# A change to a kernel

A Trainium2 kernel in raw Bass. Each change is traced through the code before it is run; then its result is given, and at the end why.

## The inputs

The reference program's inputs, by name, type and shape:

~~~text
L0_attn_hidden_states: float32 [32, 256, 128]
L0_attn_Wq: float32 [128, 128]
L0_attn_bq: float32 [128]
L0_attn_Wk: float32 [128, 128]
L0_attn_bk: float32 [128]
L0_attn_Wv: float32 [128, 128]
L0_attn_bv: float32 [128]
L0_attn_rel_bias: float32 [32, 16]
L0_ffn_w_up: float32 [512, 128]
L0_ffn_w_down: float32 [128, 512]
L1_attn_w_attn: float32 [128, 384]
L1_attn_b_attn: float32 [384]
L1_attn_w_proj: float32 [128, 128]
L1_attn_b_proj: float32 [128]
L1_ffn_Wr: float32 [128, 8]
L1_ffn_W1: float32 [8, 128, 512]
L1_ffn_b1: float32 [8, 512]
L1_ffn_W2: float32 [8, 512, 128]
L1_ffn_b2: float32 [8, 128]
L2_attn_W_in: float32 [512, 128]
L2_attn_conv_w: float32 [256, 1, 4]
L2_attn_conv_b: float32 [256]
L2_attn_W_x: float32 [96, 256]
L2_attn_W_dt: float32 [256, 64]
L2_attn_b_dt: float32 [256]
L2_attn_log_A: float32 [256, 16]
L2_attn_D_param: float32 [256]
L2_attn_W_out: float32 [128, 256]
L2_attn_ln_w: float32 [128]
L2_attn_ln_b: float32 [128]
L2_ffn_router_weight: float32 [32, 128]
L2_ffn_e_score_bias: float32 [32]
L2_ffn_gate_up_proj: float32 [32, 128, 128]
L2_ffn_down_proj: float32 [32, 128, 64]
L2_ffn_shared_gate_w: float32 [128, 128]
L2_ffn_shared_up_w: float32 [128, 128]
L2_ffn_shared_down_w: float32 [128, 128]
L3_attn_Wz: float32 [128, 128]
L3_attn_bz: float32 [128]
L3_attn_Wh: float32 [128, 128]
L3_attn_bh: float32 [128]
L3_attn_swish_beta: float32 []
L3_attn_ln_gamma: float32 [128]
L3_attn_ln_beta: float32 [128]
L3_ffn_U1: float32 [128, 32]
L3_ffn_V1: float32 [32, 512]
L3_ffn_b1: float32 [512]
L3_ffn_U2: float32 [512, 32]
L3_ffn_V2: float32 [32, 128]
L3_ffn_b2: float32 [128]
~~~

## The kernel

This version passes the check below. Parts that the changes do not touch are left out, as marked.

~~~python
import math
from contextlib import ExitStack
import numpy as np
import concourse.bass as bass
from concourse import mybir
F32 = mybir.dt.float32
BF16 = mybir.dt.bfloat16
HOST_BF16 = mybir.dt.np(BF16)
ALU = mybir.AluOpType
ACT = mybir.ActivationFunctionType
AX = mybir.AxisListType
P = 128
B, S, D = 32, 256, 128
TILES = B * S // P
# ... lines 15 to 17 left out
def wait(eng, sem, value):
    if not isinstance(value, int) or value > 0:
        eng.wait_ge(sem, value)
# ... lines 21 to 105 left out
def attention(nc, res, name, w, causal, held):
# ... lines 107 to 113 left out
    with ExitStack() as ctx:
# ... lines 115 to 124 left out
        rest = sc.sb("rest", [P, 2 * S])
        parts = sc.sb("parts", [P, 2, NPART, S], BF16)
        Qp, Kp, V = held["Qp"], held["Kp"], held["V"]
        Mx = [sc.sb(f"Mx{i}", [P, TB, H]) for i in range(2)]
        mparts = [sc.sb(f"mparts{i}", [P, TB, P // H, H], BF16) for i in range(2)]
        mrow = [sc.sb(f"mrow{i}", [2 * H, S], BF16) for i in range(2)]
        probs = sc.sb("Pr", [P, NP, 2 * S])
        Pr = [probs[:, i] for i in range(NP)]
        osb = [sc.sb(f"osb{i}", [P, S]) for i in range(2)]
        rc = [sc.sb(f"rc{i}", [P, TB, 4]) for i in range(2)]
        prod = [sc.sb(f"prod{i}", [P, TB, 4, DH]) for i in range(2)]
        Sx = [sc.ps(f"Sx{i}", [P, 2 * S]) for i in range(2)]
        SA = [sc.ps(f"SA{i}", [P, 2 * S]) for i in range(2)]
        SB = sc.ps("SB", [P, 2 * S])
        O = [sc.ps(f"O{i}", [P, 2 * S]) for i in range(2)]
        OT = [O[i][:, S:2 * S] for i in range(2)]
        TURN = sc.ps("TURN", [P, 2 * S])
        mps = TURN[:, 0:P].bitcast(BF16)
        if causal:
            y = [sc.sb(f"y{i}", [P, TB, D]) for i in range(2)]
            yT = sc.sb("yT", [P, S])
            brest = sc.sb("brest", [1, P])
            bpart = [sc.sb(f"bpart{i}", [1, P], BF16) for i in range(NPART)]
            bparts, onesb = sc.sb("bparts", [NPART, P], BF16), sc.sb("onesb", [NPART, P], BF16)
        else:
            near_q, near_k = (sc.sb(n, [NPART * 32, H, 64], BF16) for n in ("near_q", "near_k"))
            fold = sc.sb("fold", [NPART * 32, 32], BF16)
            tmp, dif, var, nvar = (sc.sb(n, [P, TILES]) for n in ("tmp", "dif", "var", "nvar"))
            share, total, thr = sc.sb("share", [P, 512]), sc.sb("total", [P, 2]), sc.sb("thr", [P, 2, 2])
            above, below = sc.sb("above", [P, 2, 512]), sc.sb("below", [P, 2, 512])
        SEMS = ("w v_zero cleared k_cleared ones consts late_consts xn_ready xn_used xt_ready qk_mm qk_ev first_part v_mm v_ready seq split_done written packed "
                "mx_mm red_done mseq mp_ready mt_mm mrow_ready mpacked sa_mm sb_mm ea_done eb_done pv_done "
                "o_ev ot_mm cseq fin rseq yt_mm yt_ev pr_mm pr_done bsplit bplaced "
                "idents norm_step var_ready root_ready tern_loaded abs_done shares_mm thr_ready tern").split()
        s = {n: sc.sem(n) for n in SEMS}
        LATE = 4
        def slot(b, j):
            return (b + 2, j - LATE) if j >= LATE else (b + 1, j + 8 - LATE)
        SLOTS = 2 * NPART + 2
        packing = [nc.dram_tensor(f"{name}_packing{i}", [SLOTS, DH, H, S], BF16, kind="Internal").ap()
                   for i in range(2)]
        ROWS3 = NPART * DH
        ident, identb = res["ident"], res["identb"]
        weights = (held["wu"], held["wd"])
        if causal:
            w_in, W_ALL = held["second_loaded"], 16 * len(held["second"])
        else:
            loads = [(wqkv[:], w["wqkv"]), (bqk[:], w["bqk"]), (bv[:], w["bv"]), (fold[:], w["fold"])]
            w_in, W_ALL = s["w"], 16 * len(loads)
            x_in = [sc.sem(f"x_in{i}") for i in range(TILES // FIRST)]
            x_rows = w["x"].rearrange("b (t p) d -> p (b t) d", p=P)
            bias = BiasSetup(nc, sc, w, near_q, near_k, [Sx[0], Sx[1]], probs)
        def pair(bank, wd):
            return bank[:, 0:2 * wd].rearrange("p (u q) -> p u q", u=2)
        with nc.Block() as block:
            @block.sync
            def _(sp):
                def part_of_x(i):
                    t = slice(i * FIRST, (i + 1) * FIRST)
                    sp.dma_start(x[:, t], x_rows[:, t]).then_inc(x_in[i], 16)
                def constants(k, sem):
                    sp.wait_ge(s["k_cleared"], k + 1)
                    sp.dma_start(Kp[k][MROW:MROW + 2], w["krows"][0:2]).then_inc(sem, 16)
                    sp.dma_start(Kp[k][CROW:CROW + CROWS], w["krows"][2:2 + CROWS]).then_inc(sem, 16)
                    sp.wait_ge(s["cleared"], k + 1)
                    sp.wait_ge(bias.stored, 16)
                    for i in range(NPART):
                        sp.dma_start(Qp[k][CROW + 8 * i:CROW + 8 * i + 8], bias.steps[i]).then_inc(sem, 16)
                if causal:
                    for k in range(BUF):
                        sp.dma_start(Qp[k][CROW:CROW + CROWS], w["zrows"]).then_inc(s["consts"], 16)
                else:
                    part_of_x(0)
                    for dst, src in loads:
                        sp.dma_start(dst, src).then_inc(s["w"], 16)
                    for i in range(1, TILES // FIRST):
                        part_of_x(i)
                    for dst, n in zip(weights, ("up", "down")):
                        sp.dma_start(dst[:], w[n]).then_inc(s["tern_loaded"], 16)
                def step(b, k, a, x_, m, c, p):
                    if a:
                        kb = (k + 3) % BUF
                        dram = packing[kb % 2]
                        if not causal and b == -3:
                            bias.store(sp)
                        if not causal and b <= 0:
                            sp.wait_ge(s["cleared"], kb + 1)
                            sp.wait_ge(s["k_cleared"], kb + 1)
                        if causal and b == -1:
                            sp.wait_ge(s["bsplit"], 5)
                            for i in range(NPART):
                                sp.dma_start(bparts[i:i + 1], bpart[i][:]).then_inc(s["bplaced"], 16)
                        wait(sp, s["split_done"], b + 4)
                        sp.dma_start(dram[0:2 * NPART].rearrange("n e h q -> (e h) n q"),
                                     parts[:].rearrange("p c i q -> p (c i) q")).then_inc(s["written"], 16)
                        sp.dma_start(dram[2 * NPART:SLOTS].rearrange("n e h q -> (e h) n q"),
                                     parts[:, 1, 0:2, :]).then_inc(s["written"], 16)
                        if not causal and b == -3:
                            bias.place(sp)
                            constants(0, s["consts"])
                        wait(sp, s["written"], 32 * (b + 4))
                        if m:
                            wait(sp, s["mpacked"], 16 * (b + 2))
                        for j in range(3):
                            r = slice(j * ROWS3, (j + 1) * ROWS3)
                            sp.dma_start(Qp[kb][r], dram[0:NPART].rearrange("n e h q -> (n e) h q"))\
                                .then_inc(s["packed"], 16)
                            sp.dma_start(Kp[kb][r], dram[NPART + j:2 * NPART + j].rearrange("n e h q -> (n e) h q"))\
                                .then_inc(s["packed"], 16)
                    if not causal and b == -3:
                        constants(1, s["consts"])
                    if not causal and b == -2:
                        constants(2, s["late_consts"])
                        constants(3, s["late_consts"])
                    if not causal and b == 4:
                        for n, t in held["second"].items():
                            sp.dma_start(t[:], held["sources"][n]).then_inc(held["second_loaded"], 16)
                run_steps(sp, step)
            @block.gpsimd
            def _(g):
                def clear():
                    for k in range(BUF):
                        nc.gpsimd.memset(Kp[k][64:128].rearrange("p h q -> p (h q)").bitcast(F32), 0.0)\
                            .then_inc(s["k_cleared"], 1)
                        g.wait_ge(s["k_cleared"], k + 1)
                        nc.gpsimd.memset(V[k][:], 0.0).then_inc(s["v_zero"], 1)
                        g.wait_ge(s["v_zero"], k + 1)
                        nc.gpsimd.memset(V[k][:, :, :, DH:DH + 1], 1.0).then_inc(s["ones"], 1)
                        g.wait_ge(s["ones"], k + 1)
# ... lines 254 to 273 left out
                def step(b, k, a, x_, m, c, p):
# ... lines 275 to 279 left out
                    wait(g, s["written"], 32 * bb)
                    wait(g, s["first_part"], bb + 1)
                    q2, r2 = (t[:].rearrange("p (c q) -> p c q", c=2) for t in (qk32, rest))
                    for out in (r2, parts[:, :, 1, :]):
                        nc.gpsimd.tensor_tensor(out, q2, parts[:, :, 0, :], ALU.subtract).then_inc(s["seq"], 1)
                    wait(g, s["seq"], 2 * bb + 2)
                    wait(g, s["packed"], 6 * 16 * bb)
                    wait(g, s["pv_done"], 16 * b)
                    nc.gpsimd.tensor_tensor(parts[:, :, 2, :], r2, parts[:, :, 1, :], ALU.subtract)\
                        .then_inc(s["split_done"], 1)
                run_steps(g, step)
            @block.scalar
            def _(act):
# ... lines 293 to 313 left out
                def project(bb):
                    wait(act, s["xn_used"], bb + 1)
                    wait(act, s["v_mm"], bb)
                    nc.scalar.activation(xnT[:], TURN[:, 0:S], ACT.Copy).then_inc(s["xt_ready"], 1)
                def split(bb):
                    wait(act, s["qk_mm"], bb + 1)
                    wait(act, s["split_done"], bb)
                    wait(act, s["written"], 32 * bb)
                    nc.scalar.activation(qk32[:, 0:S], TURN[:, 0:S], ACT.Identity, bias=bqs[:], scale=scale)\
                        .then_inc(s["qk_ev"], 1)
                    nc.scalar.activation(qk32[:, S:2 * S], TURN[:, S:2 * S], ACT.Identity, bias=bqk[:, 1:2])\
                        .then_inc(s["qk_ev"], 1)
                    wait(act, s["qk_ev"], 2 * bb + 2)
                    nc.scalar.activation(parts[:, :, 0, :], qk32[:].rearrange("p (c q) -> p c q", c=2), ACT.Copy)\
                        .then_inc(s["first_part"], 1)
# ... lines 329 to 332 left out
                def step(b, k, a, x_, m, c, p):
                    for j in range(8):
# ... lines 335 to 343 left out
                        if m and j == LATE + 1:
# ... lines 345 to 369 left out
            def _(v):
                def clear_Q(k):
                    nc.vector.memset(Qp[k][64:128].rearrange("p h q -> p (h q)").bitcast(F32), 0.0)\
                        .then_inc(s["cleared"], 1)
# ... lines 374 to 412 left out
                if not causal:
                    nc.vector.memset(res["ones"][:], 1.0)
# ... lines 415 to 444 left out
                def step(b, k, a, x_, m, c, p):
                    if a:
                        bb = b + 3
                        wait(v, s["xn_used"], bb - 1)
                        for t in range(TB):
                            nc.vector.tensor_scalar(xn[(k + 3) % 2][:, t], x[:, TB * bb + t],
                                                    mean[:, bass.ds(TB * bb + t, 1)],
                                                    rstd[:, bass.ds(TB * bb + t, 1)],
                                                    ALU.subtract, ALU.mult).then_inc(s["xn_ready"], 1)
                    if not causal and b == -3:
                        bias.split(v)
                        v.wait_ge(s["ones"], BUF)
# ... lines 457 to 465 left out
                    for j in range(8):
                        bb, jj = slot(b, j)
                        if (x_ if j >= LATE else m):
                            for t in range(TB):
                                wait(v, s["mx_mm"], W * (16 * bb + (2 * jj + t + 1)))
                                wd = P * (t + 1) if causal else S
                                nc.vector.tensor_reduce(
                                    Mx[(k + 2 - (j < LATE)) % 2][:, t, 2 * jj:2 * jj + 2],
                                    Sx[t][:, 0:2 * wd].rearrange("p (h q) -> p h q", h=2), AX.X, ALU.max
                                ).then_inc(s["red_done"], 1)
                        if m and j == LATE - 1:
# ... lines 477 to 485 left out
                        if a and j == 5:
                            bb = b + 3
                            wait(v, s["v_mm"], bb + 1)
                            wait(v, s["pv_done"], 16 * (bb - 3))
                            for t in range(TB):
                                nc.vector.tensor_tensor(
                                    V[(k + 3) % BUF][:, t, :, 0:DH],
                                    TURN[:, t * P:t * P + P].rearrange("p (h e) -> p h e", h=H),
                                    bv[:].rearrange("p (h e) -> p h e", h=H), ALU.add).then_inc(s["v_ready"], 1)
# ... lines 495 to 504 left out
            def _(pe):
# ... lines 506 to 523 left out
                def maxima_bias(j):
                    for t in range(TB):
                        both = pair(Sx[t], S)
                        for r in range(4):
                            q0 = t * P + 32 * r
                            lo = max(q0 - 32, 0)
                            nc.tensor.matmul(both[32 * r:32 * r + 32, :, lo:q0 + 32], fold[:],
                                             near_q[:, 2 * j:2 * j + 2, lo - q0 + 32:64],
                                             start=False, stop=True).then_inc(s["mx_mm"], 1)
# ... lines 533 to 564 left out
                    wait(pe, s["eb_done"], 8 * b + 2 * c + 2)
                    for i in range(4):
                        h, r = 4 * c + i, 32 * i
                        nc.tensor.matmul(O[c % 2][r:r + 32, 0:S], V[k][:, 0, h, :], Pr[h % NP][:, 0:S],
                                         start=True, stop=False)
                    for i in range(4):
                        h, r = 4 * c + i, 32 * i
                        nc.tensor.matmul(O[c % 2][r:r + 32, S - K1Q:S], V[k][:, 1, h, :],
                                         Pr[h % NP][:, K0Q:K0Q + K1Q], start=False, stop=True)\
                            .then_inc(s["pv_done"], 1)
                def turn(b, c):
                    wait(pe, s["o_ev"], 4 * b + c + 1)
                    for t in range(TB):
                        last = nc.tensor.transpose(OT[c % 2][:, t * P:t * P + P], osb[c % 2][:, t * P:t * P + P], ident[:])
                    last.then_inc(s["ot_mm"], 1)
                uses = {"T": (3, "xt_ready", 1), "K": (3, "qk_ev", 2), "Y": (-1, "yt_ev", 1),
                        "M": (1, "mrow_ready", 1), "V": (3, "v_ready", 2), "R": (-1, "pr_done", 1)}
                order = [u for u in uses if causal or u not in "YR"]
                def claim(use, b):
                    at = order.index(use)
                    for n, u in enumerate(order):
                        off, sem, times = uses[u]
                        done = b + off + (1 if n < at else 0)
                        wait(pe, s[sem], times * max(0, min(done, B)) + (1 if u == "R" else 0))
                def first_waits(b, j):
                    if b == -2 and j == 0:
                        pe.wait_ge(s["abs_done"], 2)
# ... lines 592 to 601 stand in the diff
                    bb = b + 3
                    if not causal and b == 0:
                        pe.wait_ge(bias.placed_k, NPART * 16)
                    if c:
                        wait(pe, s["mpacked"], 16 * (b + 1))
                        wait(pe, s["v_ready"], 2 * (b + 1))
                    for j in range(8):
                        if c:
                            if j == 0:
                                scores_near(b, k, 0)
                            if j < 7:
                                scores_near(b, k, j + 1)
                            scores_far(b, k, j)
                        if not causal:
                            first_waits(b, j)
                            if x_ and j == LATE:
# ... lines 618 to 631 stand in the diff
                            for t in range(TB):
                                last = nc.tensor.transpose(
                                    mps[:, t * P:t * P + P],
                                    mparts[(k + 1) % 2][:, t].rearrange("p i h -> p (i h)"), identb[:])
                            last.then_inc(s["mt_mm"], 1)
                        if causal and p and j == 4:
                            wait(pe, s["cseq"], 3 * 4 * b)
                            claim("Y", b)
                            for t in range(TB):
                                last = nc.tensor.transpose(TURN[:, t * P:t * P + P], y[(k + 1) % 2][:, t], ident[:])
                            last.then_inc(s["yt_mm"], 1)
                        if causal and p and j == 7:
                            wait(pe, s["yt_ev"], b)
                            wait(pe, s["bplaced"], NPART * 16)
                            claim("R", b)
                            for t in range(TB):
                                nc.tensor.matmul(TURN[:, t * P:t * P + P], yT[:, t * P:t * P + P], wproj[:],
                                                 start=True, stop=False)
                                last = nc.tensor.matmul(TURN[:, t * P:t * P + P], onesb[:], bparts[:],
                                                        start=False, stop=True)
                            last.then_inc(s["pr_mm"], 1)
                        if causal and b == -2 and j == LATE:
                            pe.wait_ge(s["consts"], BUF * 16)
                        if causal and x_ and j == LATE:
                            wait(pe, s["packed"], 6 * 16 * (b + 3))
                        if causal and (x_ if j >= LATE else m):
                            maxima(slot(b, j)[0], (k + 2 - (j < LATE)) % BUF, slot(b, j)[1])
                        if a and j == 5:
# ... lines 660 to 663 left out
                            last.then_inc(s["v_mm"], 1)
# ... lines 665 to 668 left out
                        if a and j == 0:
                            wait(pe, s["xn_ready"], 2 * bb + 2)
# ... lines 671 to 673 left out
                            last.then_inc(s["xn_used"], 1)
                        if a and j == 1:
                            wait(pe, s["xt_ready"], bb + 1)
# ... lines 677 to 680 left out
                            last.then_inc(s["qk_mm"], 1)
# ... lines 682 to 689 left out
class BiasSetup:
    def __init__(self, nc, sc, w, near_q, near_k, banks, scratch):
        self.nc, self.w, self.near_q, self.near_k = nc, w, near_q, near_k
        self.NPART, self.N = NPART, N = 3, 768
# ... lines 694 to 699 left out
        (self.loaded, self.made, self.got, self.seq, self.stored, self.placed_q, self.placed_k) = (
            sc.sem("bias_" + n) for n in "loaded made got seq stored placed_q placed_k".split())
# ... lines 702 to 705 left out
    def store(self, sp):
        sp.wait_ge(self.seq, 5)
        sp.dma_start(self.lines.rearrange("i h n -> h i n"), self.lparts[:]).then_inc(self.stored, 16)
    def place(self, eng):
        N = self.N
# ... lines 711 to 723 left out
    def split(self, v):
        line, lrest, lparts, seq = self.line, self.lrest, self.lparts, self.seq
        vector = self.nc.vector
        v.wait_ge(self.got, 2)
        vector.tensor_copy(lparts[:, 0], line).then_inc(seq, 1)
        v.wait_ge(seq, 1)
        vector.tensor_tensor(lrest, line, lparts[:, 0], ALU.subtract).then_inc(seq, 1)
        v.wait_ge(seq, 2)
        vector.tensor_copy(lparts[:, 1], lrest).then_inc(seq, 1)
        v.wait_ge(seq, 3)
        vector.tensor_tensor(line, lrest, lparts[:, 1], ALU.subtract).then_inc(seq, 1)
        v.wait_ge(seq, 4)
        vector.tensor_copy(lparts[:, 2], line).then_inc(seq, 1)
# ... lines 737 to 739 left out
def attention_constants():
    bf = HOST_BF16
# ... lines 742 to 748 left out
    krows = np.zeros((2 + 24, H, S), bf)
# ... lines 750 to 752 left out
    keep = np.tril(np.ones((P, P), bool))
    maskq = np.where(keep, 0.0, -1e30).astype(bf)
    return {"hot": hot, "krows": krows, "zrows": np.zeros((24, H, S), bf), "maskq": maskq, "maskk": np.ascontiguousarray(maskq.T),
            "ident": np.eye(P, dtype=np.float32), "identb": np.eye(P, dtype=bf),
            "fold": np.ascontiguousarray(np.tile(np.eye(32, dtype=bf)[::-1], (3, 1)))}
# ... lines 758 to 764 left out
def ternary_ffn(nc, res, name):
    x, ident = res["x"], res["ident"]
    C = 4
    norm_factors(nc, res, name + "n", then="rms")
    with ExitStack() as ctx:
# ... lines 770 to 779 left out
        U = [sc.ps(f"U{i}", [P, GT]) for i in range(3)]
        OUT = [sc.ps(f"OUT{i}", [P, G, D]) for i in range(2)]
        SS = sc.ps("SS", [P, 512])
        xn_ready, xn_used, xt_ready, up_mm, gelu, sq_done, ss_mm, ms_ready, rms_ready, inv_ready, down_mm, added, half_ready, summed = (
            sc.sem(n) for n in "xn_ready xn_used xt_ready up_mm gelu sq_done ss_mm ms_ready rms_ready inv_ready down_mm added half_ready summed".split())
        block = ctx.enter_context(nc.Block())
        @block.vector
        def _(v):
            nc.vector.memset(half[:], 0.5).then_inc(half_ready, 1)
            def step(g, k, on):
# ... lines 790 to 800 left out
                if on(3):
                    wait(v, xn_used, g + 2)
                    normed(nc, v, res, xn[(k + 1) % 2], g + 3, res["rstd2"], xn_ready)
# ... lines 804 to 828 left out
        def _(act):
            def step(g, k, on):
                if on(2):
                    wait(act, xn_used, g + 3)
                    wait(act, up_mm, C * (g + 1))
                    nc.scalar.activation(xnT[k][:], T[:], ACT.Copy).then_inc(xt_ready, 1)
                if on(1):
                    wait(act, sq_done, C * g)
                    wait(act, down_mm, g)
                    for c in range(C):
                        n = C * (g + 1) + c
                        wait(act, up_mm, n + 1)
                        nc.scalar.activation(hT[(k + 1) % 2][:, c], U[(C * (k + 1) + c) % 2][:],
# ... lines 842 to 844 left out
        def _(pe):
            def step(g, k, on):
                if on(2):
                    wait(pe, xn_ready, G * (g + 3))
                    wait(pe, xt_ready, g + 2)
                    for t in range(G):
                        last = nc.tensor.transpose(T[:, t * P:t * P + P], xn[k][:, t], ident[:])
                    last.then_inc(xn_used, 1)
                if on(1):
                    wait(pe, xt_ready, g + 2)
                    for c in range(C):
                        n = C * (g + 1) + c
                        wait(pe, gelu, n - 1)
                        nc.tensor.matmul(U[(C * (k + 1) + c) % 2][:], wu[:, c], xnT[(k + 1) % 2][:],
                                         start=True, stop=True).then_inc(up_mm, 1)
                if on(0):
                    wait(pe, summed, 2 * g + 2)
                    wait(pe, ms_ready, g)
                    for t in range(G):
                        last = nc.tensor.matmul(SS[:, t:t + 1], ssum[:, t * P:t * P + P], res["ones"][:, 0:1],
# ... lines 865 to 877 left out
    def load(sp, only=None):
# ... lines 879 to 898 left out
def lowrank_ffn(nc, res, name, out):
    x, ident = res["x"], res["ident"]
    C, R = 4, 32
# ... lines 902 to 904 left out
    with ExitStack() as ctx:
# ... lines 906 to 911 left out
        U = [sc.ps(f"U{c}", [P, GT]) for c in range(C)]
        OUT = sc.ps("OUT", [P, G, D])
        xn_ready, xn_used, xt_ready, p_mm, p_ready, up_mm, gelu, q_mm, q_ready, out_mm, raised, added, stored = (
            sc.sem(n) for n in "xn_ready xn_used xt_ready p_mm p_ready up_mm gelu q_mm q_ready out_mm raised added stored".split())
# ... lines 916 to 924 left out
        def _(q):
            q.wait_ge(loaded, LOADS)
            for g in range(GROUPS):
                q.wait_ge(xn_ready, G * (g + 1))
# ... lines 929 to 931 left out
        def _(v):
            def step(g, k, on):
                if on(4):
                    wait(v, xn_used, g + 3)
                    normed(nc, v, res, xn[k], g + 4, res["rstd"], xn_ready)
# ... lines 937 to 951 left out
        def _(act):
            act.wait_ge(loaded, LOADS)
            def step(g, k, on):
                if on(2):
                    wait(act, xn_used, g + 3)
                    wait(act, p_mm, g + 2)
                    nc.scalar.activation(xnT[:], T[:], ACT.Copy).then_inc(xt_ready, 1)
                if on(1):
                    wait(act, up_mm, g + 2)
                    wait(act, q_mm, g)
                    for c in range(C):
                        nc.scalar.activation(hT[(k + 1) % 2][:, c], U[c][:], ACT.Gelu_apprx_tanh,
# ... lines 964 to 966 left out
        def _(pe):
            pe.wait_ge(loaded, LOADS)
            def step(g, k, on):
                if on(1):
                    wait(pe, p_ready, g + 2)
                    wait(pe, gelu, C * (g + 1))
                    for c in range(C):
                        r = slice(R * c, R * c + R)
                        last = nc.tensor.matmul(U[c][:], v1[r, :], pT[r, :], start=True, stop=True)
# ... lines 976 to 988 left out
                if on(2):
                    wait(pe, xt_ready, g + 3)
                    wait(pe, p_ready, g + 2)
                    nc.tensor.matmul(PP[:], u1[:], xnT[:], start=True, stop=True).then_inc(p_mm, 1)
                if on(3):
                    wait(pe, xn_ready, G * (g + 4))
                    wait(pe, xt_ready, g + 3)
                    for t in range(G):
                        last = nc.tensor.transpose(T[:, t * P:t * P + P], xn[(k + 1) % 2][:, t], ident[:])
                    last.then_inc(xn_used, 1)
            straight(pe, step, GROUPS, 3, back=1)
def expert_choice(nc, res, name, w, load_next):
    x, ident = res["x"], res["ident"]
    E, C = 8, 4
    N = TILES * P
    K = 2 * N // E
    ROW = D + E
    A = K // P
# ... lines 1007 to 1013 left out
    with ExitStack() as outer:
# ... lines 1015 to 1018 left out
        iota, slot = so.sb("iota", [TILES, K]), so.sb("slot", [P, A])
# ... lines 1020 to 1026 left out
        def late_loads(sp):
            sp.dma_start(sum_v, x[:]).then_inc(copied, 16)
            for dst, src in ((w1, "w1"), (w2, "w2"), (b1, "b1"), (b2, "b2"), (iota, "iota"), (slot, "slot")):
# ... lines 1030 to 1032 left out
        with ExitStack() as ctx:
# ... lines 1034 to 1048 left out
            U = [sc.ps(f"U{i}", [P, GT]) for i in range(2)]
            OUT = [sc.ps(f"OUT{i}", [P, G, D]) for i in range(2)]
            LIST = [sc.ps(f"LIST{i}", [P, 2, 256]) for i in range(2)]
            hot_ready, passed, list_mm, lseq, turned, listed, xn_used, xt_ready, up_mm, gelu, down_mm, scaled, bsplit, bias_ready = (
                sc.sem(n) for n in ("hot_ready passed list_mm lseq turned listed xn_used xt_ready up_mm gelu down_mm scaled "
# ... lines 1054 to 1095 left out
            def _(v):
# ... lines 1097 to 1114 left out
                def place(n):
# ... lines 1116 to 1118 left out
                    for i in range(2):
                        last = nc.vector.tensor_tensor(skip[:, 2 * i:2 * i + 2], slot[:, G * q + 2 * i:G * q + 2 * i + 2],
# ... lines 1121 to 1155 left out
            def _(act):
                def evac(n):
                    act.wait_ge(xn_used, n + 1)
                    wait(act, up_mm, C * (n - 1))
                    nc.scalar.activation(xnT[n % 2][:], T[:], ACT.Copy).then_inc(xt_ready, 1)
                def gelus(n):
                    e = n // QUARTERS
                    wait(act, down_mm, n - 1)
                    for c in range(C):
                        act.wait_ge(up_mm, n * C + c + 1)
                        nc.scalar.activation(hT[n % 2][:, c], U[c % 2][:], ACT.Gelu,
# ... lines 1167 to 1173 left out
            def _(pe):
# ... lines 1175 to 1183 left out
                def turn(n):
                    pe.wait_ge(gathered[n % NX], 64 * (n // NX + 1))
                    wait(pe, xt_ready, n)
                    for t in range(G):
                        last = nc.tensor.transpose(T[:, t * P:t * P + P], xg[n % NX][:, t, 0:D], ident[:])
                    last.then_inc(xn_used, 1)
                def up(n):
                    e = n // QUARTERS
                    pe.wait_ge(xt_ready, n + 1)
                    for c in range(C):
                        wait(pe, gelu, n * C + c - 1)
                        nc.tensor.matmul(U[c % 2][:], w1[:, e, c * P:c * P + P], xnT[n % 2][:],
# ... lines 1196 to 1226 left out
def router_scores(nc, res, so, name, w, wts, E, loads, late_loads, keep):
    x, ident = res["x"], res["ident"]
    with ExitStack() as ctx:
# ... lines 1230 to 1240 left out
        loaded, xn_ready, xn_used, xt_ready, lt_mm, rows_ready, lg_mm, copied, seq, exped = (
            sc.sem(n) for n in "loaded xn_ready xn_used xt_ready lt_mm rows_ready lg_mm copied seq exped".split())
        block = ctx.enter_context(nc.Block())
        @block.sync
        def _(sp):
            sp.dma_start(wr[:], w["wr"]).then_inc(loaded, 16)
            loads(sp)
            for g in range(GROUPS):
                wait(sp, xn_ready, G * (g + 1))
# ... lines 1250 to 1254 left out
        def _(act):
            def step(g, k, on):
                if on(1):
                    wait(act, xn_used, g + 2)
                    wait(act, lt_mm, g)
                    nc.scalar.activation(xnT[(k + 1) % 2][:], T[(k + 1) % 2][:], ACT.Copy).then_inc(xt_ready, 1)
# ... lines 1261 to 1265 left out
            act.wait_ge(seq, 2)
            nc.scalar.activation(wts[:], wts[:], ACT.Exp).then_inc(exped, 1)
        @block.tensor
        def _(pe):
            pe.wait_ge(loaded, 16)
            def step(g, k, on):
                if on(1):
                    wait(pe, xn_ready, G * (g + 2))
                    wait(pe, xt_ready, g)
                    for t in range(G):
                        last = nc.tensor.transpose(T[(k + 1) % 2][:, t * P:t * P + P], xn[(g + 1) % NX][:, t], ident[:])
                    last.then_inc(xn_used, 1)
                if on(0):
                    wait(pe, xt_ready, g + 1)
# ... lines 1280 to 1290 left out
        def _(v):
            def step(g, k, on):
                if on(2):
                    wait(v, xn_used, g + 1)
                    wait(v, kept[(g + 2) % NX], 16 * ((g + 2) // NX))
                    normed(nc, v, res, xn[(g + 2) % NX], g + 2, res["rstd"], xn_ready)
# ... lines 1297 to 1303 left out
            nc.vector.tensor_reduce(top[:], wts[:], AX.X, ALU.max).then_inc(seq, 1)
            v.wait_ge(seq, 1)
            nc.vector.tensor_tensor(wts[:], wts[:], top[:].unsqueeze(2).to_broadcast(shape), ALU.subtract).then_inc(seq, 1)
            v.wait_ge(exped, 1)
            nc.vector.tensor_reduce(tot[:], wts[:], AX.X, ALU.add).then_inc(seq, 1)
            v.wait_ge(seq, 3)
            nc.vector.reciprocal(top[:], tot[:]).then_inc(seq, 1)
            v.wait_ge(seq, 4)
            nc.vector.tensor_tensor(wts[:], wts[:], top[:].unsqueeze(2).to_broadcast(shape), ALU.mult)
def choose(nc, res, name, wts, E, K, crow, span, rows_v, held):
    BL = TILES * E // P
    U32 = mybir.dt.uint32
    with ExitStack() as ctx:
        sc = Scope(nc, ctx, name + "c")
        same, before, tcol, loaded = held
# ... lines 1319 to 1326 left out
        turned, seq, counted, total, off_mm, ranked, ended, spread, spanned, weighed = (
            sc.sem(n) for n in "turned seq counted total off_mm ranked ended spread spanned weighed".split())
# ... lines 1329 to 1364 left out
        def _(v):
            n = [0]
            def then(ins):
                n[0] += 1
                ins.then_inc(seq, 1)
                v.wait_ge(seq, n[0])
# ... lines 1371 to 1395 left out
            for j in range(BL):
                then(nc.vector.tensor_tensor_scan(pre[:, j], res["ones"][:], eq[:, j], 0.0, ALU.mult, ALU.add))
# ... lines 1398 to 1411 left out
            for j in range(BL):
                then(nc.vector.tensor_tensor_scan(junk[:, j], res["ones"][:], pre[:, j], 0.0, ALU.mult, ALU.add))
# ... lines 1414 to 1430 left out
def choose_constants():
    r = np.arange(P)
    same = (r[:, None] % 8 == r[None, :] % 8)
    before = same & (r[:, None] < r[None, :])
    k = np.arange(2 * TILES * P // 8, dtype=np.float32)
    return {"iota": np.tile(k, (TILES, 1)), "slot": k.reshape(-1, P).T, "tcol": k[:TILES].reshape(TILES, 1),
            "same": same.astype(np.float32), "before": before.astype(np.float32)}
def routed_and_recurrence(nc, res, name, load_next):
# ... lines 1439 to 1442 left out
    with ExitStack() as ctx:
# ... lines 1444 to 1472 left out
        names = ("zeroed xn_ready xn_used xt_ready lg_mm rseq exp_in exped comb_ready ct_mm ct_read c_out "
# ... lines 1474 to 1505 left out
        def _(v):
# ... lines 1507 to 1514 left out
            def norm_group(b):
                wait(v, s["xn_used"], b)
                normed(nc, v, res, xn, b, res["rstd"], s["xn_ready"])
# ... lines 1518 to 1662 left out
        def _(act):
            def evac(b, j):
                wait(act, s["xn_used"], b + 1)
                wait(act, s["u_mm"], b * NQ - NQ)
                nc.scalar.activation(xnT[j][:], M0[:], ACT.Copy).then_inc(s["xt_ready"], 1)
# ... lines 1668 to 1720 left out
        def _(pe):
            pe.wait_ge(loaded, LOADS)
            pe.wait_ge(s["zeroed"], 1)
            def turn(b):
                wait(pe, s["xn_ready"], b * G + G)
# ... lines 1726 to 1728 left out
                last.then_inc(s["xn_used"], 1)
            def logits(b, j):
                wait(pe, s["xt_ready"], b + 1)
# ... lines 1732 to 1735 left out
            def turn_weights(b):
                wait(pe, s["comb_ready"], b + 1)
                wait(pe, s["xt_ready"], b + 1)
# ... lines 1739 to 1795 left out
def routed_constants():
    fresh = np.ones((P, G, 32), np.float32)
    fresh[:, :, 0] = 0.0
    return {"fresh": fresh}
def state_space(nc, res, name, load_next):
    x, ident = res["x"], res["ident"]
    NB, N, CH = GT // S, 16, 2
    with ExitStack() as ctx:
        sc = Scope(nc, ctx, name)
        held, loaded, LOADS = res["state"]
        win, wk, wdl, wbc, wdt, wout = (held[n] for n in "win cw wdl wbc wdt wout".split())
        cbias, bdt, dpar, lnw, lnb, la, sel = (held[n] for n in "cbias bdt dpar lnw lnb la sel".split())
        A = sc.sb("A", [P, CH, N])
        shift, grow, lower = (sc.sb(n, [P, TILES]) for n in ("shift", "grow", "lower"))
        tmp, dif, var = (sc.sb(n, [P, TILES]) for n in ("tmp", "dif", "var"))
        PADW = S + 3
        xn = sc.sb("xn", [P, G, D])
        xnp = sc.sb("xnp", [P, NB, PADW])
        u = [sc.sb(f"u{i}", [P, CH, GT]) for i in range(2)]
        sz = [sc.sb(f"sz{i}", [P, CH, GT]) for i in range(2)]
        dtA = [sc.sb(f"dtA{i}", [P, CH, GT]) for i in range(2)]
        dtu = [sc.sb(f"dtu{i}", [P, CH, GT]) for i in range(2)]
        et, least = sc.sb("et", [P, CH, GT]), sc.sb("least", [P, 1])
        dtl, bf, br = sc.sb("dtl", [P, GT]), sc.sb("bf", [P, GT]), sc.sb("br", [P, GT])
        bc = [sc.sb(f"bc{i}", [P, GT], BF16) for i in range(2)]
        Q = 4
        inp = [sc.sb(f"inp{i}", [P, CH, GT]) for i in range(Q)]
        Bs = [sc.sb(f"Bs{i}", [P, GT]) for i in range(Q)]
# ... lines 1824 to 1830 stand in the diff
        Y = [sc.ps(f"Y{c}", [P, GT]) for c in range(CH)]
        CC = sc.ps("CC", [P, GT])
        M = sc.ps("M", [P, GT])
        brows = nc.dram_tensor(name + "_brows", [2, 2 * N, GT], F32, kind="Internal").ap()
        names = ("set_up seta part var_ready root_ready factored xn_ready f_mm m_read u_ready sz_ready pseq rest_copied bc_ready capped ln_done dt_done dtu_done "
                 "dt_ready b_out cc_mm dA_done mulB scanned mulC c_in mulC_pool y_mm y_read out_mm grown summed").split()
        s = {n: sc.sem(n) for n in names}
        block = ctx.enter_context(nc.Block())
        U, BF_AT, ET_AT = 9, 7, 6
        SUMS = {0: (0,), 1: (1,), 4: (2,), 5: (3,), 6: (4, 5), 14: (13,), 15: (14, 15)}
        SUMS.update({n: (n - 1,) for n in range(7, 14)})
        SKIP_AT = 14
        b_in = [sc.sem(f"b_in{i}") for i in range(Q)]
        DT_MIN, DT_MAX = 0.001, 0.1
        CAP = math.expm1(DT_MAX - DT_MIN)
        def by_vector(m):
            return m // N * (N - len(MOVED)) + sum(n not in MOVED for n in range(m % N + 1))
        def by_pool(m):
            return m // N * len(MOVED) + sum(n in MOVED for n in range(m % N + 1))
        def wait_product(eng, m):
            if m >= 0 and m % N in MOVED:
                wait(eng, s["mulC_pool"], by_pool(m))
            elif m >= 0:
                wait(eng, s["mulC"], by_vector(m))
        @block.sync
        def _(sp):
            def step(g, k, on):
# ... lines 1858 to 1866 stand in the diff
                        kk, nn = (k, n + 3) if n < N - 3 else ((k + 1) % 2, n + 3 - N)
# ... lines 1868 to 1873 stand in the diff
                            sp.dma_start(Cs[i][:], bass.AP(brows.tensor, ((k + 1) % 2 * 2 * N + N + nn) * GT,
                                                           [[0, P], [1, GT]])).then_inc(s["c_in"], 16)
            straight(sp, step, GROUPS, 1, back=1)
        @block.gpsimd
        def _(pool):
            def rest_of_rows(b, j):
                wait(pool, s["m_read"], U * b + BF_AT)
                wait(pool, s["rest_copied"], b)
                wait(pool, s["mulB"], N * (b - 1) + 14)
                wait(pool, s["capped"], b + 1 if b else 0)
                nc.gpsimd.tensor_tensor(br[64:P], bf[64:P], bc[j][64:P], ALU.subtract).then_inc(s["pseq"], 1)
                wait(pool, s["pseq"], b + 1)
            def last_rows(b, j):
                wait(pool, s["rest_copied"], b + 1)
                wait(pool, s["mulB"], N * (b - 1) + 16)
                wait(pool, s["dt_ready"], b + 1 if b else 0)
                nc.gpsimd.tensor_tensor(bc[j][96:P], br[96:P], bc[j][96:P], ALU.subtract).then_inc(s["bc_ready"], 1)
                wait(pool, s["bc_ready"], b + 1)
            def mulB(m, n, k):
                wait(pool, b_in[n % Q], 16 * (m // Q + 1))
                wait(pool, s["dtu_done"], m // N + 1)
                wait(pool, s["scanned"], m + 1 - Q)
                nc.gpsimd.tensor_tensor(inp[n % Q][:], dtu[k][:], Bs[n % Q][:].unsqueeze(1).to_broadcast([P, CH, GT]),
                                        ALU.mult).then_inc(s["mulB"], 1)
            def cap(b):
                wait(pool, s["m_read"], U * b + ET_AT)
                nc.gpsimd.tensor_scalar(et[:], et[:], CAP, 0.0, ALU.min, ALU.max).then_inc(s["capped"], 1)
            def mulC(m, n):
                wait(pool, s["c_in"], 16 * len(MOVED) * (m // N + 1))
                wait(pool, s["scanned"], m + 1)
                wait(pool, s["y_mm"], CH * (m + 1 - Q))
                C = Cs[MOVED.index(n)][:].unsqueeze(1).to_broadcast([P, CH, GT])
# ... lines 1906 to 1912 left out
            def step(g, k, on):
                for n in range(N):
                    if n < N - 2 and on(0):
                        mulB(g * N + (n + 2), n + 2, k)
                    if n - 1 in MOVED and on(0):
# ... lines 1918 to 1930 left out
        def _(act):
# ... lines 1932 to 1936 left out
            def first():
# ... lines 1938 to 1940 left out
                for t in range(G):
                    nc.scalar.activation(xn[:, t], x[:, t], ACT.Identity, bias=shift[:, t:t + 1],
                                         scale=res["rstd2"][:, t:t + 1]).then_inc(s["xn_ready"], 1)
                wait(act, s["f_mm"], 1)
                wait(act, s["set_up"], 1)
                nc.scalar.activation(xnp[:, :, 3:PADW], M[:].rearrange("p (b s) -> p b s", b=NB), ACT.Identity,
                                     bias=lnb[:], scale=lnw[:]).then_inc(s["m_read"], 1)
                root(3, G, TILES)
                wait(act, s["f_mm"], 2)
                nc.scalar.activation(u[0][:, 0], Y[0][:], ACT.Identity, bias=cbias[:, 0:1]).then_inc(s["m_read"], 1)
                root(4, G, TILES)
                wait(act, s["f_mm"], 3)
                nc.scalar.activation(u[0][:, 1], Y[1][:], ACT.Identity, bias=cbias[:, 1:2]).then_inc(s["m_read"], 1)
                wait(act, s["m_read"], 3)
                nc.scalar.activation(u[0][:], u[0][:], ACT.Silu).then_inc(s["u_ready"], 1)
                wait(act, s["f_mm"], 4)
                nc.scalar.activation(dtl[:], CC[:], ACT.Copy).then_inc(s["m_read"], 1)
                for c, bank in ((0, M), (1, Y[0])):
                    wait(act, s["f_mm"], 5 + c)
                    nc.scalar.activation(et[:, c], bank[:], ACT.Exp, bias=bdt[:, c:c + 1]).then_inc(s["m_read"], 1)
                wait(act, s["f_mm"], 7)
                nc.scalar.activation(bf[:], Y[1][:], ACT.Copy)
                nc.scalar.activation(bc[0][:], Y[1][:], ACT.Copy).then_inc(s["m_read"], 1)
# ... lines 1964 to 1969 left out
                for c, bank in ((0, M[:]), (1, dA[1][:, 1])):
                    wait(act, s["f_mm"], 8 + c)
                    nc.scalar.activation(sz[0][:, c], bank, ACT.Copy).then_inc(s["m_read"], 1)
            def first_gate():
                wait(act, s["m_read"], U)
                nc.scalar.activation(sz[0][:], sz[0][:], ACT.Silu).then_inc(s["sz_ready"], 1)
            def front(g, k, n):
                b, j = g + 1, (k + 1) % 2
                if n == 0:
                    wait(act, s["f_mm"], U * (b - 1) + 1)
                    if b == 1:
                        wait(act, s["factored"], 6)
                    for t in range(G):
                        at = b * G + t
                        nc.scalar.activation(xn[:, t], x[:, at], ACT.Identity, bias=shift[:, at:at + 1],
                                             scale=res["rstd2"][:, at:at + 1]).then_inc(s["xn_ready"], 1)
                if n == 1:
                    wait(act, s["f_mm"], U * b + 1)
                    nc.scalar.activation(xnp[:, :, 3:PADW], M[:].rearrange("p (b s) -> p b s", b=NB), ACT.Identity,
                                         bias=lnb[:], scale=lnw[:]).then_inc(s["m_read"], 1)
                if n in (3, 5):
                    c = (n - 3) // 2
                    wait(act, s["y_read"], CH * g)
                    wait(act, s["f_mm"], U * b + 2 + c)
                    nc.scalar.activation(u[j][:, c], M[:], ACT.Identity, bias=cbias[:, c:c + 1]).then_inc(s["m_read"], 1)
                if n == 6:
                    wait(act, s["m_read"], U * b + 3)
                    nc.scalar.activation(u[j][:], u[j][:], ACT.Silu).then_inc(s["u_ready"], 1)
                if n == 7:
                    wait(act, s["f_mm"], U * b + 4)
                    nc.scalar.activation(dtl[:], M[:], ACT.Copy).then_inc(s["m_read"], 1)
                if n in (8, 9):
                    c = n - 8
                    wait(act, s["f_mm"], U * b + 5 + c)
                    wait(act, s["dt_done"], b)
                    nc.scalar.activation(et[:, c], M[:], ACT.Exp, bias=bdt[:, c:c + 1]).then_inc(s["m_read"], 1)
                if n == 10:
                    wait(act, s["f_mm"], U * b + 7)
                    wait(act, s["bc_ready"], b)
                    wait(act, s["b_out"], 16 * b)
                    nc.scalar.activation(bf[:], M[:], ACT.Copy)
                    nc.scalar.activation(bc[j][:], M[:], ACT.Copy).then_inc(s["m_read"], 1)
# ... lines 2012 to 2017 left out
                if n in (11, 12):
                    c = n - 11
                    wait(act, s["y_read"], CH * g)
                    wait(act, s["f_mm"], U * b + 8 + c)
                    nc.scalar.activation(sz[j][:, c], M[:], ACT.Copy).then_inc(s["m_read"], 1)
# ... lines 2023 to 2025 left out
                if n == 13:
                    wait(act, s["m_read"], U * b + 9)
# ... lines 2028 to 2033 left out
            def decay(m, n, k):
                wait(act, s["scanned"], m - 1)
                if m == 1:
                    wait(act, s["m_read"], U)
# ... lines 2038 to 2058 left out
        def _(v):
# ... lines 2060 to 2109 left out
            def first():
                wait(v, s["m_read"], ET_AT)
# ... lines 2112 to 2133 left out
            def step(g, k, on):
                if on(0):
                    wait(v, s["dt_ready"], g + 1)
                for n in range(N):
# ... lines 2138 to 2150 left out
                    if on(0) and n not in MOVED:
# ... lines 2152 to 2160 left out
        def _(pe):
            pe.wait_ge(loaded, LOADS)
            def first():
                wait(pe, s["xn_ready"], G)
# ... lines 2165 to 2168 left out
                wait(pe, s["m_read"], 1)
# ... lines 2170 to 2178 left out
                wait(pe, s["m_read"], 4)
# ... lines 2180 to 2184 left out
                wait(pe, s["m_read"], 5)
# ... lines 2186 to 2188 left out
            def claim(b, i):
                if i == 0:
                    wait(pe, s["summed"], b - 2)
                wait(pe, s["m_read"], U * b + i)
            def front(g, k, n):
                b, j = g + 1, (k + 1) % 2
                if n == 1:
                    wait(pe, s["xn_ready"], G * (b + 1))
# ... lines 2197 to 2230 left out
            def step(g, k, on):
                if g < 0:
                    first()
                for n in range(N):
                    if on(0) and n < N - 1 and n != 2 and n + 1 not in MOVED:
                        spread_C(g * N + (n + 1), n + 1, k)
                    if on(1) and n == N - 1:
                        wait(pe, s["bc_ready"], g + 2)
                        if 0 not in MOVED:
# ... lines 2240 to 2242 left out
                    if on(-1) and n == 13:
                        wait(pe, s["y_read"], CH * g)
                        if on(1):
                            wait(pe, s["m_read"], U * (g + 1) + 9)
# ... lines 2247 to 2251 left out
                    if on(0):
                        if n == 0 and g == 0:
                            wait(pe, s["m_read"], BF_AT)
# ... lines 2255 to 2272 left out
def program(nc, a, out):
    with ExitStack() as ctx:
        sc = Scope(nc, ctx, "g")
        res = {"x": sc.sb("x", [P, TILES, D]), "stats": sc.sb("stats", [P, TILES, 6]),
               "mean": sc.sb("mean", [P, TILES]), "rstd": sc.sb("rstd", [P, TILES]), "rstd2": sc.sb("rstd2", [P, TILES]),
               "ident": sc.sb("ident", [P, P]), "identb": sc.sb("identb", [P, P], BF16),
               "ones": sc.sb("ones", [P, P]),
# ... lines 2280 to 2298 left out
def l1_ffn(nc, res, a):
    w = {n: a["L2_" + n] for n in "win cw wdl wbc wdt wout cbias bdt dpar lnw lnb la".split()}
    load_next = state_weights(nc, res, {**w, "sel": a["c_bsel"]})
    expert_choice(nc, res, "f3", {"wr": a["L1_ffn_Wr"], "w1": a["L1_w1"], "b1": a["L1_b1"], "w2": a["L1_w2"],
                                  "b2": a["L1_b2"], **{n: a["c_" + n] for n in "same before iota slot tcol".split()}}, load_next)
# ... lines 2304 to 2394 left out
~~~

## The check

Each version is built for the chip and then run in the instruction-level simulator with its race detector on. The run must end, and the outputs must be finite and agree with the reference within bounds. A version can fail by a data race, a semaphore race, a deadlock, NaN or inf, wrong values, a read of memory that it has not written, or a refusal by the build. The simulator fills memory that was never written with NaN and refuses most reads of bytes that still belong to an earlier tile.

## Change 1, to the kernel above

~~~diff
--- before.py
+++ after.py
@@ -592,10 +592,11 @@
                         nc.tensor.matmul(SA[1][:, 0:2], res["ones"][:], total[:], start=True, stop=True)\
                             .then_inc(s["shares_mm"], 1)
                     if b == -2 and j == LATE:
-                        pe.wait_ge(s["consts"], 10 * 16)
+                        pe.wait_ge(s["consts"], 5 * 16)
                         pe.wait_ge(bias.placed_q, NPART * 16)
                     if b == -1 and j == LATE:
                         pe.wait_ge(s["thr_ready"], 2)
+                        pe.wait_ge(s["consts"], 10 * 16)
                     if b == 0 and j == LATE:
                         pe.wait_ge(s["late_consts"], 10 * 16)
                 def step(b, k, a, x_, m, c, p):
@@ -618,14 +619,13 @@
                                 wait(pe, s["packed"], 6 * 16 * (b + 3))
                             if (x_ if j >= LATE else m):
                                 maxima(slot(b, j)[0], (k + 2 - (j < LATE)) % BUF, slot(b, j)[1])
+                                maxima_bias(slot(b, j)[1])
                             if c:
                                 if j == 0:
                                     add_bias(pair(SA[0], S), 0, 0, s["sa_mm"])
                                 add_bias(pair(SB, S), j, P, s["sb_mm"])
                                 if j < 7:
                                     add_bias(pair(SA[(j + 1) % 2], S), j + 1, 0, s["sa_mm"])
-                            if (x_ if j >= LATE else m):
-                                maxima_bias(slot(b, j)[1])
                         if m and j == LATE + 1:
                             wait(pe, s["mp_ready"], b + 2)
                             claim("M", b)
@@ -1824,7 +1824,7 @@
         h = [sc.sb(f"h{i}", [P, CH, GT]) for i in range(2)]
         hc = [sc.sb(f"hc{i}", [P, CH, GT]) for i in range(Q)]
         yy = sc.sb("yy", [P, CH, GT])
-        MOVED = (2, 5)
+        MOVED = (2, 5, 8)
         Cs = [sc.sb(f"Cs{i}", [P, GT]) for i in range(len(MOVED))]
         diag = sc.sb("diag", [P, CH, P])
         dA = [sc.ps(f"dA{i}", [P, CH, GT]) for i in range(2)]
@@ -1858,9 +1858,6 @@
                 if 1 <= g <= 13:
                     load_next(sp, g - 1)
                 for n in range(N):
-                    if on(1) and n == 11:
-                        wait(sp, s["m_read"], U * (g + 1) + BF_AT)
-                        sp.dma_start(brows[(k + 1) % 2], bf[0:2 * N, :]).then_inc(s["b_out"], 16)
                     if on(0) if n < N - 3 else on(1):
                         if n == N - 3:
                             wait(sp, s["b_out"], 16 * (g + 2))
@@ -1868,6 +1865,9 @@
                         wait(sp, s["mulB"], g * N + (n + 3) + 1 - Q)
                         sp.dma_start(Bs[nn % Q][:], bass.AP(brows.tensor, (kk * 2 * N + nn) * GT, [[0, P], [1, GT]]))\
                             .then_inc(b_in[nn % Q], 16)
+                    if on(1) and n == 11:
+                        wait(sp, s["m_read"], U * (g + 1) + BF_AT)
+                        sp.dma_start(brows[(k + 1) % 2], bf[0:2 * N, :]).then_inc(s["b_out"], 16)
                     if on(1) and n == N - 2:
                         wait(sp, s["mulC_pool"], len(MOVED) * (g + 1))
                         for i, nn in enumerate(MOVED):
~~~

### Trace

1. The hunks, in order.
   - PE `first_waits`: the `consts` wait at b == -2 drops from 160 to 80, and a wait for 160 appears at b == -1, j == LATE.
   - PE step: `maxima_bias` (banks Sx, semaphore `mx_mm`) moves ahead of the `add_bias` calls (banks SA, SB; `sa_mm`, `sb_mm`).
   - `state_space`: MOVED gains 8, so `Cs` has three tiles, and `by_pool`, `by_vector`, `c_in` and `mulC_pool` counts change.
   - Sync queue: the `brows` store (`b_out`) moves below the `Bs` load in the same trip.

2. Which buffer does the b = -2 wait protect? `slot(-2, 4)` gives (0, 0), and kb = 0 is batch 0's buffer at b = -3. So `maxima` at b = -2, j = 4..7 reads Qp[0] and Kp[0]. At b = -1, j = 0..3 gives `slot` (0, 4..7), still buffer 0; j = 4 gives (1, 0), buffer 1. The buffers needed match the placement of the two waits.

3. Who increments `consts`? In the non-causal call, `constants(0, s["consts"])` issues two Kp DMAs and NPART = 3 Qp DMAs, each 16, for 80. `constants(1, s["consts"])` issues another five for 160. Buffers 2 and 3 use `late_consts`. The old wait asked for the complete total, so no subset could satisfy it.

4. Can the second five be in flight while 80 is awaited? Both calls sit in SP's step b = -3. Between them SP waits `written` to 32 and issues six packing DMAs on `packed`. The `mpacked` wait needs m and would be for 16 * (-1), which `wait` skips. `constants(1)` then waits `k_cleared` >= 2, `cleared` >= 2 and `bias.stored` >= 16. Nothing there waits on `consts`, and no printed wait makes SP follow PE's 80.

5. Does one SP queue order completion? The Trainium skill's DMA page says completion is not FIFO per issuing engine. It also says that two in-flight DMAs sharing a semaphore can reach a threshold from the later one's partial increments; an HWDGE DMA on k < 16 engines even writes its remaining 16 - k at once. So 80 can be reached with, say, 70 from set 0 and 10 from set 1, while a row of Qp[0] or Kp[0] is still landing.

6. Does another PE wait close it? `bias.placed_q` counts the placement DMAs, issued before `constants(0)`. `packed` >= 96 counts the six packing DMAs into rows of Qp[0] and Kp[0], issued after `constants(0)`, but PE waits for it only after its `consts` wait. Could set 1 be held back by `cleared` >= 2? The Vector lines that clear later buffers are left out. SP's b = -2 packing also needs `cleared` >= 2, but no visible line ties it to PE's wait. The wait for 80 stays ambiguous.

7. `maxima_bias` moved: its `start=False` matmuls add into Sx after `maxima` has written Sx, on the same in-order PE stream. `add_bias` touches SA and SB. The per-t `mx_mm` counts keep their order, and Vector's release of Sx is only earlier. No cycle appears.

8. Store moved: at n = 11 the load now ahead waits `mulB` >= 16g + 11, for product 10 of the current group. Pool's next-group `rest_of_rows` waits `mulB` 16g + 14; the printed `mulB` chain needs current-group `b_in` and `scanned`, not the next `b_out`. At g = -1 `on(0)` is false, so the load is skipped. `b_out` is still waited for at n = 13 before the next group's `Bs` load.

9. MOVED: group 0 loads three `Cs` tiles, and Pool waits `c_in` 48. The reload waits `mulC_pool` 3(g + 1), so increments of different groups cannot mix. `C = Cs[MOVED.index(8)]` exists. `by_pool(8)` = 3 and `by_vector(9)` = 10 - 3 = 7, matching the skips `n not in MOVED`. PE skips `spread_C` for 8 by `n + 1 not in MOVED`. `hc` reuse in `mulC` waits `y_mm` 2(m - 3). Some CC bookkeeping is left out. The extra tile is 2 KiB per partition if GT is 512; the total cannot be formed.

10. Weighing: the remaining hunks hold on printed lines. The wait for 80 can be met by increments of either constant set, so the race detector is expected to report a semaphore race in the first attention block.

Verdict before the run: it fails with a semaphore race (chance of passing: 8 in 100).

### Result

The version failed with a semaphore race.

~~~text
SemaphoreRace: SP (I-96) increments semaphore 106:a0_consts from 80 to 96 and is not ordered after PE (I-5473)'s wait for it >= 80, which can be met by SP (I-81) (incremented it to 16), SP (I-82) (incremented it to 32), SP (I-85) (incremented it to 48), SP (I-86) (incremented it to 64), SP (I-87) (incremented it to 80) and also by SP (I-82) (incremented it to 32), SP (I-85) (incremented it to 48), SP (I-86) (incremented it to 64), SP (I-87) (incremented it to 80) and this update: on hardware the wait may pass after either.
~~~

## Trying a fix

Steps 5 and 6 found it. I-81 to I-87 are `constants(0)`, and I-96, from 80 to 96, is the first increment of `constants(1)`. PE's wait I-5473 for 80 can count it instead of I-81. Buffer 1's five DMAs need their own semaphore, keeping the split wait.

~~~diff
--- before.py
+++ after.py
@@ -153,5 +153,5 @@
             share, total, thr = sc.sb("share", [P, 512]), sc.sb("total", [P, 2]), sc.sb("thr", [P, 2, 2])
             above, below = sc.sb("above", [P, 2, 512]), sc.sb("below", [P, 2, 512])
-        SEMS = ("w v_zero cleared k_cleared ones consts late_consts xn_ready xn_used xt_ready qk_mm qk_ev first_part v_mm v_ready seq split_done written packed "
+        SEMS = ("w v_zero cleared k_cleared ones consts next_consts late_consts xn_ready xn_used xt_ready qk_mm qk_ev first_part v_mm v_ready seq split_done written packed "
                 "mx_mm red_done mseq mp_ready mt_mm mrow_ready mpacked sa_mm sb_mm ea_done eb_done pv_done "
                 "o_ev ot_mm cseq fin rseq yt_mm yt_ev pr_mm pr_done bsplit bplaced "
@@ -233,5 +233,5 @@
                                 .then_inc(s["packed"], 16)
                     if not causal and b == -3:
-                        constants(1, s["consts"])
+                        constants(1, s["next_consts"])
                     if not causal and b == -2:
                         constants(2, s["late_consts"])
@@ -597,5 +597,5 @@
                     if b == -1 and j == LATE:
                         pe.wait_ge(s["thr_ready"], 2)
-                        pe.wait_ge(s["consts"], 10 * 16)
+                        pe.wait_ge(s["next_consts"], 5 * 16)
                     if b == 0 and j == LATE:
                         pe.wait_ge(s["late_consts"], 10 * 16)
~~~

`consts` then ends at 80, so its wait needs all five DMAs of buffer 0, and `next_consts` reaches 80 only when buffer 1's five have landed. The new name costs one more semaphore in each attention call; 106 for `a0_consts` suggests room under 256. A left-out waiter on `consts` for 160 would deadlock, and the third `Cs` tile or the MOVED bookkeeping may hide a later fault. These risks look small. Chance of passing: 86 in 100.

The patched version passed the check.

The run confirms that the race is gone and that the split wait holds; the patched version was not run on a chip. The patch cures the fault: PE's two waits, on `consts` and `next_consts`, are now each for a complete total. It adds no wait, gives up no part of the change, and costs one semaphore name. The other hunks passed only together, so none is proven alone. A separate semaphore is not the only remedy, though the try says that buffer 1's DMAs need one: an SP wait for `consts` at 80 just before `constants(1)` would order I-96 after all five increments of buffer 0, at the price of holding the SP queue there; that was not run.

## Why change 1 failed

The passing kernel waited for `10 * 16`, the whole total, which no smaller subset of the ten DMAs can reach.

The Trainium skill's DMA page gives the rule: completion is not FIFO per issuing engine, and DMAs in flight on one semaphore can fill a count early. On a chip the wait could therefore pass before the constant rows of buffer 0 land; not run.

The trace in hindsight. Steps 3 to 6 decided it. Step 5's "70 from set 0 and 10 from set 1" is an illustration that fits the DMA page; the message's case is 64 and 16.

Step 6's question about `cleared` >= 2 needed no left-out lines: in `constants` the two `Kp` DMAs are issued before that wait, so it can hold back only set 1's `Qp` DMAs, and I-96, likely the first `Kp` DMA of set 1, stands ahead of it. Step 8 relied on the printed `mulB` chain, and step 9 on partly left-out CC lines; the patched version leaves both areas as the change made them and passes, so those doubts close for the simulator.

To carry over. When a wait on a DMA semaphore is lowered to part of its total, list every DMA that adds to that semaphore and may be in flight before the wait passes; if a later one can fill the count, give the two batches separate semaphores, or order the later one after the wait or after all the increments that the wait is meant to count.
